# A change to a kernel

A Trainium2 kernel in Tile. Each change is traced through the code before it is run; then its result is given, and at the end why.

## The inputs

From the reference program:

~~~python
kernel_name = 'mk_conv_preact_d2_conv_nchw32_f4a4f8'
def setup_inputs(seed: int = 0):
    np.random.seed(seed)
    _w = jnp.asarray
    def _rec_inputs():
        import jax
        import jax.numpy as jnp
        _gk = jax.random.key(seed)
        x = 0.007807 + 0.1251 * jax.random.normal(jax.random.fold_in(_gk, 1), (32, 32, 128, 128), jnp.float32)
        return x
    x = _rec_inputs()
    def _L0_conv_setup():
        import jax, jax.numpy as jnp
        import numpy as np
        NUM_ITER = 5
        B_S, C, N_C = (32, 32, 128)
        key = jax.random.key(seed)
        X = jax.random.normal(key, (B_S, C, N_C, N_C), dtype=jnp.float32)
        A = jnp.einsum('bcij,bckj->bcik', X, X) / N_C
        A = A + 0.001 * jnp.eye(N_C, dtype=jnp.float32)
        return {'A': A}
    _L0_conv_all = _L0_conv_setup()
    _L0_conv_in = {k: v for k, v in _L0_conv_all.items() if k in ()}
    del _L0_conv_all
    def _L1_conv_setup():
        import jax, jax.numpy as jnp
        import numpy as np
        M1 = 32
        M2 = 32
        key = jax.random.key(seed)
        k1, k2, k3 = jax.random.split(key, 3)
        in_ch, out_ch = (32, 32)
        scale = 1.0 / (in_ch * out_ch)
        x = jax.random.normal(k1, (8, in_ch, 256, 256), dtype=jnp.float32)
        weights1 = scale * jax.random.uniform(k2, (in_ch, out_ch, M1, M2), dtype=jnp.float32)
        weights2 = scale * jax.random.uniform(k3, (in_ch, out_ch, M1, M2), dtype=jnp.float32)
        return {'x': x, 'weights1': weights1, 'weights2': weights2}
    _L1_conv_all = _L1_conv_setup()
    _L1_conv_in = {k: v for k, v in _L1_conv_all.items() if k in ('weights1', 'weights2', )}
    del _L1_conv_all
    return {
        "x": x,
        "L1_conv_weights1": _L1_conv_in["weights1"],
        "L1_conv_weights2": _L1_conv_in["weights2"],
    }
~~~

## The kernel

This version passes the check below.

~~~python
from contextlib import ExitStack
import concourse.bass as bass
import concourse.tile as tile
from concourse import mybir
from concourse.masks import make_identity
from concourse._compat import with_exitstack
F32 = mybir.dt.float32
AF = mybir.ActivationFunctionType
ALU = mybir.AluOpType
AX = mybir.AxisListType
PSUM = bass.MemoryType.PSUM
DRAM = bass.MemoryType.DRAM
P = 128
B = 32
C = 32
G = 16
LANES, LESS = 9, 5
FAR, NEAR = 27 / 9, 25 / 5
GROUPS = (20, 7, 3, 2)
QA = 3 + 12 ** (1 / 3)
QR = 2 * QA - 9
QD = 39 / QA
MS = 1 / QR
EYE = QD * MS * MS
QF = EYE / (36 / 16)
EYE_V = 3 * MS
EYE_Q = 36 / 39 * MS
QS = 16 / 39 * MS
TURNED = QS / MS
FIRST = GROUPS[0] - 1
MORE = FIRST * 8 + 6
NB = 8
EPS = 1e-5
K = 64
KK = 16
L = 32
T_FW = slice(0, 64)
T_FH = slice(64, 192)
T_IH = slice(192, 320)
T_IW = slice(320, 576)
T_COLS = 576
class InOrder:
    def __init__(self, tc):
        self.tensor, self.vector, self.scalar, self.gpsimd, self.sync = (
            Engine(tc, getattr(tc.nc, n)) for n in ("tensor", "vector", "scalar", "gpsimd", "sync")
        )
class Engine:
    def __init__(self, tc, engine):
        self.tc, self.engine = tc, engine
    def __getattr__(self, name):
        issue = getattr(self.engine, name)
        def issued(*args, **kw):
            return self.tc.keep_in_program_order(issue(*args, **kw))
        return issued
@with_exitstack
def conv_preact_kernel(
    ctx: ExitStack,
    tc: tile.TileContext,
    x: bass.AP,
    xt_in: bass.AP,
    xs_in: bass.AP,
    wk: bass.AP,
    table: bass.AP,
    out: bass.AP,
):
    nc = InOrder(tc)
    const = ctx.enter_context(tc.tile_pool(name="const", bufs=1))
    dram = ctx.enter_context(tc.tile_pool(name="dram", bufs=1, space=DRAM))
    tab = const.tile([P, T_COLS], F32, name="tab")
    nc.sync.dma_start(out=tab, in_=table)
    ident = const.tile([P, P], F32, name="ident")
    make_identity(tc.nc, ident)
    eye1 = const.tile([P, 1, P], F32, name="eye")
    nc.vector.tensor_scalar_mul(eye1[:, 0, :], ident, EYE)
    eye = eye1.to_broadcast([P, 4, P])
    eyes = []
    for n, f in (("v", EYE_V), ("q", EYE_Q), ("p", EYE_V * TURNED)):
        e = const.tile([P, 1, P], F32, name=f"eye_{n}")
        nc.vector.tensor_scalar_mul(e[:, 0, :], ident, f)
        eyes.append(e.to_broadcast([P, 4, P]))
    eye_v, eye_q, eye_p = eyes
    avg_mean = const.tile([P, P], F32, name="avg_mean")
    nc.vector.memset(avg_mean, -1.0 / 512)
    avg_v = const.tile([P, 1], F32, name="avg_v")
    nc.vector.memset(avg_v, 0.5 / (P * P))
    avg_0 = const.tile([P, 1], F32, name="avg_0")
    nc.vector.memset(avg_0, -P * P / 256)
    mid = [dram.tile([P, C, P], F32, name=f"mid{b}", tag=f"mid{b}") for b in range(B)]
    xs, od = [], []
    for i, n in enumerate(GROUPS):
        few = n <= NB
        shape = [KK // 2, P, n, 64] if few else [KK, P, B, 32]
        if i == len(GROUPS) - 1:
            od.append(dram.tile([4, KK, 16 * n, 64], F32, name=f"od{i}", tag=f"od{i}"))
            continue
        xs.append(dram.tile(shape, F32, name=f"xs{i}", tag=f"xs{i}"))
        shape = [KK, 4, 32, 8 * C] if few else [KK, 4, B, L * C]
        od.append(dram.tile(shape, F32, name=f"od{i}", tag=f"od{i}"))
    where = [(i, b) for i, n in enumerate(GROUPS) for b in range(n)]
    stp = ctx.enter_context(tc.tile_pool(name="stp", bufs=4))
    up = ctx.enter_context(tc.tile_pool(name="up", bufs=1))
    sp = ctx.enter_context(tc.tile_pool(name="sp", bufs=1))
    small = ctx.enter_context(tc.tile_pool(name="small", bufs=1))
    sets = ctx.enter_context(tc.tile_pool(name="sets", bufs=1))
    ps8 = ctx.enter_context(tc.tile_pool(name="ps8", bufs=8, space=PSUM))
    first = ExitStack()
    early = first.enter_context(tc.tile_pool(name="early", bufs=1, side="right"))
    modes = inv = None
    diags, plain = [], []
    def change():
        nonlocal modes, inv, early
        first.close()
        early = None
        modes = ctx.enter_context(tc.tile_pool(name="modes", bufs=1, side="right"))
        inv = ctx.enter_context(tc.tile_pool(name="inv", bufs=1, side="right"))
        for i in range(2):
            diags.append(modes.tile([P, 2048], F32, name=f"diag{i}"))
            plain.append(modes.tile([P, 1024], F32, name=f"plain{i}"))
    tail = False
    def page(name):
        return modes.tile([P, 1024], F32, tag="page", name=name, bufs=3)
    def bank():
        return ps8.tile([P, 4, P], F32, tag="ps", name="ps")
    def warm(n):
        ps = bank()
        for _ in range(n):
            nc.tensor.matmul(ps, ident, tab[:, 0:512], start=True, stop=True)
    def root(v, n, s):
        s0 = small.tile([P, n], F32, tag="root_0", name="root_0")
        nc.scalar.activation(s0, v, AF.Sqrt)
        yield
        q = small.tile([P, n], F32, tag="root_1", name="root_1")
        nc.vector.reciprocal(q, s0)
        nc.vector.tensor_mul(q, q, v)
        nc.vector.tensor_tensor(q, q, s0, ALU.add)
        nc.vector.tensor_scalar_mul(s, q, 0.5)
    def moments(st, ms, tag):
        n = st.shape[1]
        f = st.rearrange("p g (e t) -> p g e t", t=3)
        nc.vector.tensor_reduce(ms, f[:, :, :, 1], AX.X, ALU.add)
        yield from pause
        pm = bank()[:, 0, 0:n]
        nc.tensor.matmul(pm, avg_mean, ms, start=True, stop=True)
        nm = small.tile([P, n], F32, tag=f"{tag}_nm", name=f"{tag}_nm", bufs=2)
        nc.vector.tensor_scalar_mul(nm, pm, 2.0)
        d = small.tile([P, n, 2], F32, tag=f"{tag}_d", name=f"{tag}_d")
        nc.vector.tensor_tensor(
            d, f[:, :, :, 1], nm[:, :, None].to_broadcast([P, n, 2]), ALU.add
        )
        nc.vector.tensor_mul(d, d, d)
        nc.vector.scalar_tensor_tensor(d, d, 128.0, f[:, :, :, 2], ALU.mult, ALU.add)
        return nm, d
    pause = (None, None)
    def kept(issued):
        return issued
    def prep(bs, made):
        n = len(bs)
        nc_, ng = n * C, n * G
        first_b = bs[0]
        st = small.tile([P, ng, 6], F32, tag="a_st", name=f"a_st{first_b}", bufs=2)
        tiles = []
        parts = [(b, i) for b in bs for i in range(C // 4)]
        ahead = 3 if first_b else 8
        def load(k):
            b, i = parts[k]
            if first_b or i < 4:
                t = stp.tile([P, 2, 2 * P], F32, tag="xs", name=f"xs{b}_{i}")
            else:
                t = four("turn", True).rearrange("p (j c) x -> p j (c x)", j=2)
            src = xs_in[b, :, 2 * i : 2 * i + 2].rearrange("p g h c -> p g (h c)")
            kept(nc.scalar.dma_start(out=t, in_=src))
            tiles.append(t)
        for k in range(ahead):
            load(k)
        yield
        for k in range(len(parts)):
            for j in range(2):
                nc.vector.bn_stats(st[:, 2 * k + j, :], tiles[k][:, j, :])
            yield
            if k + ahead < len(parts):
                load(k + ahead)
        ms = small.tile([P, ng], F32, tag="a_ms", name=f"a_ms{first_b}")
        nm, d = yield from moments(st, ms, "a")
        yield from pause
        pq = bank()[:, 0, 0:nc_]
        nc.tensor.matmul(pq, avg_mean, d.rearrange("p g c -> p (g c)"), start=True, stop=True)
        if not first_b:
            warm(5)
        v = small.tile([P, nc_ + ng], F32, tag="a_v", name=f"a_v{first_b}")
        nc.vector.tensor_scalar_mul(v[:, 0:nc_], pq, -512 / (P * P))
        yield
        vg = small.tile([P, ng], F32, tag="a_vg", name=f"a_vg{first_b}")
        nc.vector.tensor_reduce(
            vg, v[:, 0:nc_].rearrange("p (g c) -> p g c", c=2), AX.X, ALU.add
        )
        nc.vector.tensor_scalar(v[:, nc_:], vg, 0.5, EPS, ALU.mult, ALU.add)
        yield
        s = small.tile([P, nc_ + ng], F32, tag="a_r_s", name=f"a_r_s{first_b}", bufs=2)
        yield from root(v, nc_ + ng, s)
        iv = small.tile([P, nc_ + ng], F32, tag="a_inv", name=f"a_inv{first_b}")
        nc.vector.reciprocal(iv, s)
        yield
        sc = small.tile([P, nc_], F32, tag="a_sc", name=f"a_sc{first_b}", bufs=2)
        nc.vector.tensor_scalar_mul(sc, iv[:, 0:nc_], MS / P)
        off = small.tile([P, ng, 2], F32, tag="a_off", name=f"a_off{first_b}", bufs=2)
        nc.vector.tensor_tensor(
            off,
            sc.rearrange("p (g c) -> p g c", c=2),
            nm[:, :, None].to_broadcast([P, ng, 2]),
            ALU.mult,
        )
        off = off.rearrange("p g c -> p (g c)")
        sn = small.tile([P, nc_], F32, tag="a_t_s", name=f"a_t_s{first_b}", bufs=3)
        for k, b in enumerate(bs):
            g, c = slice(k * G, k * G + G), slice(k * C, k * C + C)
            made[b] = (nm[:, g], sc[:, c], off[:, c], sn[:, c])
        yield
        nn = small.tile([P, ng, 2], F32, tag="a_d", name=f"a_n{first_b}")
        nc.vector.tensor_tensor(
            nn,
            s[:, 0:nc_].rearrange("p (g c) -> p g c", c=2),
            iv[:, nc_:, None].to_broadcast([P, ng, 2]),
            ALU.mult,
        )
        nn = nn.rearrange("p g c -> p (g c)")
        for far in sorted({is_far(b) for b in bs}):
            of = [k for k, b in enumerate(bs) if is_far(b) == far]
            c = slice(of[0] * C, of[-1] * C + C)
            f = EYE_Q * QS if far else EYE * QF
            nc.vector.tensor_scalar_mul(nn[:, c], nn[:, c], P * (1.5 / f) ** 2)
        yield
        yield from root(nn, nc_, sn)
        yield
    rooms = dict(b=(4, 6), xt=(10, 5), x=(3, 2), r=(4, 0), v=(3, 2), w=(3, 2), q=(4, 2))
    rooms.update(my=(4, 3), mb=(2, 4), t=(3, 2), y4=(2, 2), turn=(0, 4))
    turns = dict.fromkeys(rooms, 0)
    def four(tag, more):
        n, m = rooms[tag]
        shape = [P, 4, 2, P] if tag == "my" else [P, 4, P]
        if more:
            turns[tag] += 1
            if turns[tag] % (n + m) >= n:
                return early.tile(shape, F32, tag=tag + "_early", name=tag, bufs=m)
        return sets.tile(shape, F32, tag=tag, name=tag, bufs=n)
    def taken(ps, tag, more, f=1.0):
        t = four(tag, more)
        if f == 1.0:
            nc.scalar.copy(t, ps)
        else:
            nc.scalar.mul(t, ps, f)
        return t
    def plus(ps, f, t, tag, more):
        s = four(tag, more)
        nc.vector.scalar_tensor_tensor(s, ps, f, t, ALU.mult, ALU.add)
        return s
    def blocks(t):
        return t.rearrange("p c x -> p (c x)").rearrange("p (a c j) -> p a c j", a=4, c=4)
    def minus(eye, m, t):
        nc.gpsimd.tensor_tensor(t, eye, m, ALU.subtract)
        return t
    def products(lhsT, rhs):
        ps = bank()
        for j in range(4):
            nc.tensor.matmul(ps[:, j, :], lhsT[:, j], rhs[:, j], start=True, stop=True)
        return ps
    def transposed(t):
        ps = bank()
        for j in range(4):
            nc.tensor.transpose(ps[:, j, :], t[:, j, :], ident)
        return ps
    def is_far(b):
        return 0 < b < FIRST
    def has_more(b, g):
        return b * (C // 4) + g < MORE
    raw = {}
    def fetch(b, g):
        queue = nc.sync if is_far(b) else nc.scalar
        xt, t = four("xt", has_more(b, g)), four("b", has_more(b, g))
        kept(queue.dma_start(out=t, in_=x[b, :, 4 * g : 4 * g + 4, :]))
        kept(queue.dma_start(out=xt, in_=xt_in[b, :, 4 * g : 4 * g + 4, :]))
        raw[b, g] = xt, t
    norms = []
    def staged(b, g, nm, sc, off, sn):
        m = four("x", has_more(b, g))
        xt, mb = raw.pop((b, g))
        def on_scalar(t, x, offset, scale, c):
            c = slice(c, c + 1)
            kept(
                nc.scalar.activation(t, x, AF.Identity, bias=offset[:, c], scale=scale[:, c])
            )
        for j in range(4):
            c = 4 * g + j
            if j < 2 or not is_far(b):
                kept(
                    nc.gpsimd.tensor_scalar(
                        m[:, j, :],
                        xt[:, j, :],
                        nm[:, c // 2 : c // 2 + 1],
                        sc[:, c : c + 1],
                        ALU.add,
                        ALU.mult,
                    )
                )
            else:
                on_scalar(m[:, j, :], xt[:, j, :], off, sc, c)
            on_scalar(mb[:, j, :], mb[:, j, :], off, sc, c)
            yield
        v = minus(eye_v, mb, four("v", True)) if is_far(b) else None
        ready.append((xt, m, mb, v))
        yield
    def near_quartic(m, mb, more):
        v = plus(m, -QA * MS, products(mb, m), "v", more)
        yield
        r = four("r", more)
        nc.gpsimd.tensor_tensor(r, mb, eye, ALU.add)
        yield
        w = plus(transposed(v), 1.0, r, "w", more)
        yield from rest
        q = plus(products(v, w), QF / (16 * MS**4), eye, "q", more)
        yield from rest
        return q
    def turned(ps, more):
        t = four("turn", more)
        nc.vector.transpose(blocks(t), ps.rearrange("p c (i b) -> p b c i", b=4))
        return t
    def away(t):
        held = dram.tile([P, 512], F32, name="turn", tag="turn", bufs=12)
        kept(nc.sync.dma_start(out=held, in_=t.rearrange("p c x -> p (c x)")))
        return held
    def back(held, tag, more):
        t = four(tag, more)
        src = held.rearrange("(a i) (b x) -> (i b) a x", a=4, b=4)
        into = t.rearrange("p c x -> p (c x)").rearrange("p (a x) -> p a x", a=4)
        kept(nc.sync.dma_start(out=into, in_=src))
        return t
    def by_rows(t):
        return blocks(t).rearrange("p a c j -> p c a j")
    def far_quartic(m, mb, v, f, later, more):
        ps = products(m, mb)
        held = away(turned(ps, more))
        if later:
            yield
        nc.vector.scalar_tensor_tensor(v, ps, 1 / (9 * MS), v, ALU.mult, ALU.add)
        if not later:
            yield
        minus(eye_q, m, m)
        yield
        w = back(held, "w", more)
        yield
        yield from rest
        q = plus(products(v, by_rows(w)), 9 / (39 * MS**2 * f**2), m, "q", more)
        yield from rest
        return q
    rest = (None, None)
    def newton(g, sn, xt, m, mb, v, far, more):
        qf, et, eye_t = (QS, EYE_Q, eye_q) if far else (QF, EYE, eye)
        if far:
            q = yield from far_quartic(m, mb, v, 1.0, False, more)
        else:
            q = yield from near_quartic(m, mb, more)
        my = four("my", more)
        y = my[:, :, 0, :]
        nc.scalar.mul(y, products(q, mb if far else m), 1 / (MS * qf))
        yield from rest
        m = my[:, :, 1, :]
        ps = products(y, q) if far else products(q, y)
        if far:
            held = away(turned(ps, more))
            yield
            nc.scalar.mul(m, ps, MS / qf)
            yield
            mb = back(held, "mb", more)
            yield from rest
            yield from rest
            v = four("r", more)
            form = "p c (a j) -> p c a j"
            minus(eye_p.rearrange(form, a=4), by_rows(mb), v.rearrange(form, a=4))
            q = yield from far_quartic(m, by_rows(mb), v, TURNED, True, more)
            w, y4 = four("t", more), four("y4", more)
            nc.scalar.mul(w, products(q, by_rows(mb)), 1 / (MS * qf * TURNED))
            ps = products(q, y)
            for j in range(4):
                c = 4 * g + j
                nc.scalar.mul(y4[:, j, :], ps[:, j, :], sn[:, c : c + 1])
        else:
            nc.scalar.mul(m, ps, MS / qf)
            yield from rest
            mb = taken(transposed(m), "mb", more)
            yield from rest
            q = yield from near_quartic(m, mb, more)
            both = [bank().rearrange("p (j k) x -> p j k x", k=2) for _ in range(2)]
            for j in range(4):
                nc.tensor.matmul(both[j // 2][:, j % 2], q[:, j], my[:, j], start=True, stop=True)
            w, y4 = four("t", more), four("y4", more)
            for h in range(2):
                nc.scalar.mul(w[:, 2 * h : 2 * h + 2, :], both[h][:, :, 1, :], 1 / (MS * qf))
            for j in range(4):
                c = 4 * g + j
                nc.scalar.mul(y4[:, j, :], both[j // 2][:, j % 2, 0, :], sn[:, c : c + 1])
        yield from rest
        t = plus(products(w, q), -0.5 * et / (1.5 * qf), eye_t, "t", more)
        yield from rest
        ps = products(y4, t) if far else products(t, y4)
        nc.vector.tensor_tensor(xt, ps, xt, ALU.add)
        if not todo and lanes.count(None) == LANES - 1:
            warm(2)
        yield
    folds = {}
    settled = []
    def settle(b, g, st, xt):
        kept(nc.sync.dma_start(out=mid[b][:, 4 * g : 4 * g + 4, :], in_=xt))
        if g % 2 == 0:
            folds[b, g // 2] = sets.tile([P, 8, P], F32, tag="fold", name=f"fold{b}_{g}", bufs=3)
        f = folds[b, g // 2][:, 4 * (g % 2) : 4 * (g % 2) + 4, :]
        for half, op in enumerate((ALU.add, ALU.subtract)):
            nc.gpsimd.tensor_tensor(
                f[:, :, 64 * half : 64 * half + 64], xt[:, :, 0:64], xt[:, :, 64:128], op
            )
        for j in range(2):
            at = 8 * (g // 2 % 2) + 4 * (g // 4) + 2 * (g % 2) + j
            nc.vector.bn_stats(
                st[:, at, :], xt[:, 2 * j : 2 * j + 2, :].rearrange("p c h -> p (c h)")
            )
        settled.append(rounds)
        yield
    def forward(b, q, u):
        yield
        fs = [folds.pop((b, 2 * q + i)) for i in range(2)]
        ps = bank()
        out = ps.rearrange("p j x -> p (j x)").rearrange("p (c h) -> p c h", h=64)
        cos, sin = (slice(T_FW.start + 32 * i, T_FW.start + 32 * i + 32) for i in range(2))
        for i in (1, 0):
            rows = slice(64 * i + 32, 64 * i + 64)
            kept(
                nc.tensor.matmul(
                    out[rows, :, 1:64], tab[:, sin], fs[i][:, :, 65:128], start=True, stop=True
                )
            )
            rows = slice(64 * i, 64 * i + 32)
            kept(
                nc.tensor.matmul(out[rows], tab[:, cos], fs[i][:, :, 0:64], start=True, stop=True)
            )
        for i in (1, 0):
            rows = slice(64 * i + 32, 64 * i + 64)
            kept(
                nc.tensor.matmul(
                    out[rows, :, 0], tab[:, cos], fs[i][:, :, 64], start=True, stop=True
                )
            )
        nc.vector.transpose(
            u[:, q].rearrange("p c a l -> p (c a l)"), ps.rearrange("p j x -> p (j x)")
        )
        yield
    scales = {}
    def summed(b, st):
        mq = small.tile([P, 2, G], F32, tag="b_mq", name=f"b_mq{b}")
        _, d = yield from moments(st, mq[:, 0, :], "b")
        yield
        nc.vector.tensor_reduce(mq[:, 1, :], d, AX.X, ALU.add)
        wide = small.tile([P, 2, G, 2], F32, tag="b_wide", name=f"b_wide{b}")
        nc.vector.tensor_copy(wide, mq[:, :, :, None].to_broadcast([P, 2, G, 2]))
        wide = wide.rearrange("p k g c -> p k (g c)")
        yield from pause
        pv = bank()[:, 0, :]
        for i in range(4):
            rows = slice(C * i, C * i + C)
            nc.tensor.matmul(pv[rows, 0:1], wide[:, 1, :], avg_v, start=True, stop=True)
        nc.tensor.matmul(pv[0:C, 1:2], wide[:, 0, :], avg_0, start=True, stop=True)
        v = small.tile([P, 2], F32, tag="b_v", name=f"b_v{b}")
        nc.vector.tensor_scalar(v[:, 0:1], pv[:, 0:1], 1.0, EPS, ALU.mult, ALU.add)
        nc.vector.tensor_copy(v[0:C, 1:2], pv[0:C, 1:2])
        yield
        s = small.tile([P, 3], F32, tag="b_r", name=f"b_r{b}")
        nc.scalar.activation(s[:, 0:1], v[:, 0:1], AF.Sqrt)
        yield
        nc.vector.reciprocal(s[:, 1:2], s[:, 0:1])
        nc.vector.tensor_scalar(
            s[:, 2:3], v[:, 0:1], s[:, 1:2], s[:, 1:2], ALU.mult, ALU.mult
        )
        nc.vector.tensor_scalar(s[:, 2:3], s[:, 2:3], -0.5, 1.5, ALU.mult, ALU.add)
        r = small.tile([P, 1], F32, tag="b_inv", name=f"b_inv{b}")
        nc.vector.tensor_mul(r, s[:, 1:2], s[:, 2:3])
        scales[b] = v, r
        yield
    def spectrum(b, u):
        uv = u.rearrange("p q c a (t e l) -> p a e t (q c) l", e=2, l=4)
        ps = [bank() for _ in range(2)]
        for a in range(2):
            for i in range(2):
                for e in range(2):
                    rows = slice(64 * i, 64 * i + 64)
                    nc.tensor.matmul(
                        ps[i][64 * e : 64 * e + 64, 0:2, :],
                        tab[rows, T_FH.start + a * K : T_FH.start + (a + 1) * K],
                        uv[rows, a, e],
                        start=(a == 0),
                        stop=(a == 1),
                    )
        z = sp.tile([P, 4, P], F32, tag="sp", name="z", bufs=2)
        for i in range(2):
            nc.scalar.copy(
                z.rearrange("p t (l i c) -> p t l i c", i=2, c=G)[:, :, :, i, :],
                ps[i].rearrange("p a x -> p (a x)")[:, 0:256].rearrange(
                    "p (t c l) -> p t l c", c=G, l=4
                ),
            )
        yield
        v, r = scales.pop(b)
        ps = transposed(z)
        spec = sp.tile([P, 4, P], F32, tag="sp", name=f"spec{b}", bufs=2)
        spec = spec.rearrange("p a x -> p (a x)").rearrange("p (k q t) -> p k q t", q=4, t=8)
        nc.scalar.activation(
            spec.rearrange("p k q t -> p t (k q)"),
            ps.rearrange("p t (e k) -> p (t e) k", e=2),
            AF.Identity,
            scale=r,
        )
        yield
        nc.vector.scalar_tensor_tensor(
            spec[0:C, 0, 0, 0:1], v[0:C, 1:2], r[0:C], spec[0:C, 0, 0, 0:1], ALU.mult, ALU.add
        )
        yield
        i, j = where[b]
        if i == len(xs):
            for e, t in enumerate(diags):
                for l4 in range(4):
                    rows = slice(32 * l4, 32 * l4 + 32)
                    copy = nc.scalar.copy if l4 % 2 else nc.vector.tensor_copy
                    copy(
                        t.rearrange("p (m b l f) -> p m b l f", b=2, l=4, f=4)[rows, :, j, l4, :],
                        spec[rows, 8 * e : 8 * e + 8].rearrange("p k q (h f) -> p (k q h) f", f=4),
                    )
            if tail:
                warm(2)
            yield
            return
        kept(
            nc.sync.dma_start(
                out=xs[i][:, :, j, :].rearrange("k p m -> p k m"),
                in_=spec.rearrange("p (k e) q t -> p k (e q t)", e=KK // xs[i].shape[0]),
            )
        )
        yield
    def wide_products(i):
        n = GROUPS[i]
        wts = [t.rearrange("p (l q t o) -> p l q t o", l=4, q=4, t=4) for t in diags]
        xks = [t.rearrange("p (b m) -> p b m", b=B) for t in plain]
        def load(step):
            kk, h = divmod(step, 2)
            for l4 in range(4):
                rows = slice(32 * l4, 32 * l4 + 32)
                kept(nc.sync.dma_start(out=wts[h][rows, l4], in_=wk[kk, rows, h]))
            if not h:
                kept(nc.sync.dma_start(out=xks[kk % 2][:, 0:n, :], in_=xs[i][kk, :, 0:n, :]))
        def store(kk, om):
            kept(
                nc.sync.dma_start(
                    out=od[i][kk].rearrange("q b x -> (q b) x"),
                    in_=om,
                )
            )
        for t in diags + plain:
            nc.gpsimd.memset(t, 0.0)
        load(0)
        load(1)
        done = None
        for step in range(2 * KK):
            yield
            kk, h = divmod(step, 2)
            wt, xk = wts[h], xks[kk % 2]
            if not h:
                om = page(f"om{i}_{kk}")
            pm = bank()
            for t in range(4):
                for q in range(4):
                    nc.tensor.matmul(
                        pm[32 * q : 32 * q + 32, t, :],
                        xk[:, :, 8 * q + 4 * h + t],
                        wt[:, :, q, t, :],
                        start=True,
                        stop=True,
                    )
            nc.scalar.copy(
                om.rearrange("p (o l) -> p o l", l=L)[:, :, 16 * h : 16 * h + 16],
                pm.rearrange("p t (l o) -> p o (t l)", l=4),
            )
            if done and not h:
                store(*done)
            if h:
                done = kk, om
            if step + 2 < 2 * KK:
                load(step + 2)
        store(*done)
        yield
    def small_products(i):
        n = GROUPS[i]
        parts = [slice(32 * q, 32 * q + 4 * n) for q in range(4)] if n < NB else [slice(0, P)]
        size = 4 * n * 64
        xks = [
            t[:, size * j : size * j + size].rearrange("p (b m) -> p b m", m=64)
            for t in diags
            for j in range(2048 // size)
        ]
        wts = [t.rearrange("p (e q t o) -> p e q t o", e=2, q=4, t=4) for t in plain]
        def load_weights(kk):
            kept(nc.sync.dma_start(out=wts[kk % len(wts)], in_=wk[kk]))
        def load_spectra(k2):
            for l4 in range(4):
                rows = slice(32 * l4, 32 * l4 + 32)
                kept(
                    nc.sync.dma_start(
                        out=xks[k2 % len(xks)][rows, n * l4 : n * l4 + n, :],
                        in_=xs[i][k2, rows, 0:n, :],
                    )
                )
        def store(k2, om):
            for rows in parts:
                kept(
                    nc.sync.dma_start(
                        out=od[i][2 * k2 : 2 * k2 + 2].rearrange("e q b x -> (q b) e x")[rows],
                        in_=om.rearrange("p (e x) -> p e x", e=2)[rows],
                    )
                )
        for t in diags:
            nc.gpsimd.memset(t, 0.0)
        for kk in range(2):
            load_weights(kk)
        for k2 in range(len(xks)):
            load_spectra(k2)
        done = None
        for kk in range(KK):
            yield
            if kk % 2:
                yield
            k2, e = divmod(kk, 2)
            wt, xk = wts[kk % len(wts)], xks[k2 % len(xks)]
            if not e:
                pm = bank()
            for t in range(8):
                for q in range(4):
                    nc.tensor.matmul(
                        pm[32 * q : 32 * q + 4 * n, 2 * e + t // 4, 32 * (t % 4) : 32 * (t % 4) + 32],
                        xk[:, :, 32 * e + 8 * q + t],
                        wt[:, t // 4, q, t % 4, :],
                        start=True,
                        stop=True,
                    )
            if kk + len(wts) < KK:
                load_weights(kk + len(wts))
            if done and not e:
                store(*done)
            if e:
                om = page(f"om{i}_{k2}")[:, 0:512]
                for j, rows in enumerate(parts):
                    copy = nc.vector.tensor_copy if j % 2 else nc.scalar.copy
                    copy(om[rows], pm.rearrange("p a x -> p (a x)")[rows])
                done = k2, om
                if k2 + len(xks) < KK // 2:
                    load_spectra(k2 + len(xks))
        store(*done)
        if i == len(GROUPS) - 2:
            for t in diags:
                nc.gpsimd.memset(t, 0.0)
            for kk in range(2):
                load_weights(kk)
        yield
    def last_products(i):
        for e in range(2):
            load_input(B - GROUPS[i], e)
        for kk in range(KK):
            if kk % 4 == 0:
                yield
                om = page(f"om{i}_{kk}").rearrange("p (f s o) -> p s f o", f=4, s=8)
            if kk % 2 == 0:
                pm = bank()
            for h in range(2):
                if kk < 2:
                    wt = plain[kk][:, 512 * h : 512 * h + 512].rearrange("p (q x) -> p q x", q=4)
                else:
                    wt = late_wts[2 * kk - 4 + h]
                for q in range(4):
                    m = 8 * (kk % 8) + 2 * q + h
                    nc.tensor.matmul(
                        pm[32 * q : 32 * q + 32, 2 * (kk % 2) + h, :],
                        diags[kk // 8][:, 32 * m : 32 * m + 32],
                        wt[:, q, :],
                        start=True,
                        stop=True,
                    )
            if kk % 2:
                half = kk % 4 // 2
                copy = nc.vector.tensor_copy if half else nc.scalar.copy
                copy(
                    om[:, 4 * half : 4 * half + 4], pm.rearrange("p s (f o) -> p s f o", f=4)
                )
            if kk % 4 == 3:
                for f in range(4):
                    queue = nc.scalar if f % 2 else nc.sync
                    kept(
                        queue.dma_start(
                            out=od[i][f, kk - 3 : kk + 1].rearrange("k r x -> r k x"),
                            in_=om[f::4, :, f, :].rearrange("p (k h) o -> p k (h o)", h=2),
                        )
                    )
        warm(9)
        yield
    def weights():
        kinds = [("b", 2)] * 3 + [("x", 2), ("b", 4), ("x", 4), ("x", 10)]
        kinds += [("my", 11)] * 2 + [("r", 12)] * 3 + [("mb", 15)] * 2 + [("v", 15)] * 2
        kinds += [("w", 16)] * 2 + [("my", 16), ("r", 17), ("v", 18)] + [("q", 19)] * 3
        first = B * C // 4 - 10
        spare = []
        for half in range(4, 2 * KK):
            while not spare:
                if kinds and kinds[0][1] <= len(steps_of_last):
                    t = four(kinds.pop(0)[0], False)
                elif len(settled) > first and settled[first] < rounds - 4:
                    t = four("xt", False)
                    first += 1
                else:
                    yield
                    continue
                spare.extend([t] if len(t.shape) == 3 else [t[:, :, k, :] for k in range(2)])
            t = spare.pop(0)
            late_wts.append(t)
            kept(
                nc.sync.dma_start(
                    out=t, in_=wk[half // 2, :, half % 2].rearrange("p q t o -> p q (t o)")
                )
            )
            yield
    obs = {}
    yts = {}
    def load_products(b):
        if b < B and b not in obs:
            g, n = where[b]
            few = GROUPS[g] <= NB
            ob = page(f"or{b}") if few else inv.tile([P, 1024], F32, tag="ob", name=f"ob{b}", bufs=2)
            if g == len(GROUPS) - 1:
                pass
            elif few:
                src, dst = od[g][:, :, n : 4 * GROUPS[g] : GROUPS[g], :].rearrange("k q l x -> (k q) l x"), "p (l x) -> p l x"
            else:
                src, dst = od[g][:, :, n, :].rearrange("k q x -> (k q) x"), "p (l x) -> p (l x)"
            if g == len(GROUPS) - 1:
                src = od[g].rearrange("f k (q b l) x -> b f k q (l x)", q=4, l=4)[n]
                src, dst = src.rearrange("f k q x -> (k q) f x"), "p (l x) -> p l x"
            for e in range(2):
                kept(nc.sync.dma_start(out=ob[64 * e : 64 * e + 64].rearrange(dst, l=4), in_=src))
            obs[b] = ob
    def load_input(b, e):
        if b >= B or (b, e) in yts:
            return
        yts[b, e] = []
        for i in range(2):
            o = 16 * e + 8 * i
            turn = len(yts) + i
            if len(settled) == B * C // 4 and not folds and turn % 3 == 2:
                y = sets.tile([P, 8, P], F32, tag="fold", name=f"yt{b}_{o}", bufs=3)
            else:
                y = inv.tile([P, 8, P], F32, tag="yt", name=f"yt{b}_{o}", bufs=6)
            kept(nc.sync.dma_start(out=y, in_=mid[b][:, o : o + 8, :]))
            yts[b, e].append(y)
    stores = []
    def store():
        while stores:
            b, o, y = stores.pop(0)
            kept((nc.scalar if tail else nc.sync).dma_start(out=out[b, :, o : o + 8, :], in_=y))
    sums = []
    holding = []
    def unfold():
        while sums:
            b, o, y, d = sums.pop(0)
            engine = nc.vector if tail and o % 16 else nc.gpsimd
            for half, op in enumerate((ALU.subtract, ALU.add)):
                yh = y[:, :, 64 * half : 64 * half + 64]
                engine.tensor_tensor(yh, yh, d, op)
            stores.append((b, o, y))
    placed = {}
    def place(b):
        if GROUPS[where[b][0]] > NB:
            placed[b] = obs[b]
            return
        ob = placed[b] = inv.tile([P, 1024], F32, tag="ob", name=f"ob{b}", bufs=2)
        if where[b][0] == len(GROUPS) - 1:
            for h, copy in enumerate((nc.scalar.copy, nc.vector.tensor_copy)):
                copy(
                    ob.rearrange("p (o h f l) -> p h o f l", h=2, f=4, l=4)[:, h],
                    obs[b].rearrange("p (f l h o) -> p h o f l", f=4, l=4, h=2)[:, h],
                )
        else:
            nc.scalar.copy(
                ob.rearrange("p (o t l) -> p o t l", t=8, l=4),
                obs[b].rearrange("p (l t o) -> p o t l", l=4, t=8),
            )
    def inverse(b):
        more = where[b][1] < GROUPS[where[b][0]] - 1
        if b not in placed:
            load_products(b)
            if tail and more:
                load_products(b + 1)
            load_input(b, 0)
            yield
            place(b)
            if not tail:
                yield
        ob = placed.pop(b).rearrange("p (e j m) -> p e j m", e=2, j=4)
        if more:
            load_products(b + 1)
        pg = [bank() for _ in range(2)]
        for j in range(4):
            for e in range(2):
                rows = slice(64 * e, 64 * e + 64)
                nc.tensor.matmul(
                    pg[e][:, j, :], ob[rows, e, j, :], tab[rows, T_IH], start=True, stop=True
                )
        gts = []
        for e in range(2):
            gts.append(inv.tile([P, 4, P], F32, tag="gt", name=f"gt{b}_{e}", bufs=3))
            nc.scalar.copy(gts[e], pg[e])
        if tail and more:
            place(b + 1)
        store()
        load_input(b, 1)
        unfold()
        yield
        for e in range(2):
            store()
            py = [bank().rearrange("p j x -> p (j x)") for _ in range(4)]
            py = [p.rearrange("p (c x) -> p c x", c=4) for p in py]
            cos, sin = (slice(T_IW.start + P * i, T_IW.start + P * i + P) for i in range(2))
            for table, h in ((cos, slice(0, 65)), (sin, slice(65, 128))):
                for i in range(4):
                    rows = slice(32 * i, 32 * i + 32)
                    nc.tensor.matmul(
                        py[i][:, :, h],
                        tab[rows, table],
                        gts[e][rows, :, h],
                        start=True,
                        stop=True,
                    )
            d = page(f"d{b}_{e}").rearrange("p (c h) -> p c h", h=64)
            for i in range(2):
                for j in range(2):
                    n = 2 * (1 - i) + j
                    nc.scalar.copy(d[:, 4 * n : 4 * n + 4, :], py[n][:, :, 64:128])
                for j in range(2):
                    y = yts[b, e][i][:, 4 * j : 4 * j + 4, :]
                    y = y.rearrange("p c (s h) -> p c s h", s=2)
                    half = py[2 * i + j][:, :, None, 0:64].to_broadcast([P, 4, 2, 64])
                    nc.vector.tensor_tensor(y, half, y, ALU.add)
                unfold()
                sums.append((b, 16 * e + 8 * i, yts[b, e][i], d[:, 8 * i : 8 * i + 8, :]))
                if not i:
                    holding.append(b)
                    yield
                    holding.pop()
                    store()
            if e and more:
                load_input(b + 1, 0)
                if b + 1 not in placed:
                    place(b + 1)
            yield
        if not more:
            unfold()
            yield
            store()
    made = {}
    preps = []
    posts = []
    specs = []
    prods = []
    backs = []
    def step(queue):
        while queue and next(queue[0], queue) is queue:
            queue.pop(0)
    late_wts = []
    steps_of_last = []
    loads = []
    rounds = 0
    lanes = [None] * LANES
    due = 0
    todo = [(b, g) for b in range(B) for g in range(C // 4)]
    fetches = list(todo)
    stages = list(todo)
    ready = []
    ended = {}
    def stage():
        b, g = stages.pop(0)
        if g == 0:
            while b not in made:
                step(preps)
        while coming and (b, g) >= coming[0][0]:
            preps.append(prep(coming.pop(0)[1], made))
        norms.append(staged(b, g, *made[b]))
        if fetches:
            fetch(*fetches.pop(0))
    def end(b, g, xt):
        if g == 0:
            u = up.tile([P, 2, 8, 2, L], F32, tag="u", name=f"u{b}")
            st = small.tile([P, G, 6], F32, tag="b_st", name=f"b_st{b}", bufs=2)
            ended[b] = (u, st)
        u, st = ended[b]
        posts.append(settle(b, g, st, xt))
        if g == C // 4 - 1:
            posts.append(then(summed(b, st)))
        if g % 4 == 3:
            posts.append(forward(b, g // 4, u))
        if g == C // 4 - 1:
            posts.append(last(b, u))
    def then(following):
        specs.append(following)
        return
        yield
    def last(b, u):
        specs.append(spectrum(b, u))
        i, n = where[b]
        if n == GROUPS[i] - 1:
            specs.append(follow(i))
        return
        yield
    def follow(i):
        if i == len(GROUPS) - 1:
            prods.append(last_products(i))
        else:
            prods.append((small_products if GROUPS[i] <= NB else wide_products)(i))
        backs.append(finish(prods))
        for b in range(B):
            if where[b][0] == i:
                backs.append(inverse(b))
        yield
    def finish(queue):
        while queue:
            yield
    preps.append(prep([0], made))
    step(preps)
    coming = [((0, 0), [1])] + [((b - 2, 4 if b < FIRST else 2), [b, b + 1]) for b in range(2, B, 2)]
    fetch(*fetches.pop(0))
    stage()
    fetch(*fetches.pop(0))
    while todo or any(lanes) or posts or specs or prods or backs:
        tail = not todo and not any(lanes)
        if early and len(settled) >= MORE:
            change()
        for i in range(LANES):
            step(norms)
            step(loads)
            far = todo and is_far(todo[0][0])
            under_way = [is_far(lane[0]) for lane in lanes if lane]
            room = far or under_way.count(False) + 0.6 * under_way.count(True) < LESS
            if lanes[i] is None and todo and room and rounds >= due:
                due = max(due, rounds - 1) + (FAR if far else NEAR)
                while norms:
                    step(norms)
                b, g = todo.pop(0)
                xt = ready[0][0]
                lanes[i] = (b, g, xt, newton(g, made[b][3], *ready.pop(0), far, has_more(b, g)))
                if stages:
                    stage()
                if not todo:
                    loads.append(weights())
            if lanes[i] is not None:
                b, g, xt, steps = lanes[i]
                if (b, g) == (B - 1, C // 4 - 1):
                    steps_of_last.append(rounds)
                if next(steps, lanes) is lanes:
                    lanes[i] = None
                    end(b, g, xt)
            if i == 1 and (early or rounds % 2):
                step(preps)
            if i == 2 or tail:
                step(specs)
            if i == 3 or tail:
                step(posts)
            turn = rounds % 10 in (0, 3, 7)
            if i == 0 and not turn or tail:
                step(prods)
            if i == 0 and (turn or holding) or tail and not (posts or specs):
                step(backs)
        rounds += 1
def _order():
    import numpy as np
    return np.concatenate([np.arange(65), np.arange(127, 64, -1)])
def _table():
    import numpy as np
    k = np.concatenate([np.arange(32), np.arange(96, 128)]).reshape(4, KK).T.reshape(K)
    n = _order()
    row = 2 * np.pi * (np.outer(n, k) % P) / P
    col = 2 * np.pi * (np.outer(n, np.arange(L)) % P) / P
    t = np.zeros((P, T_COLS))
    t[:, T_FW] = np.concatenate([np.cos(col), np.sin(col)], 1)
    half = np.concatenate([np.cos(row), -np.sin(row)], 1)[0:64]
    half[0] = np.concatenate([k % 2 == 0, k % 2 == 1])
    half = half.reshape(2, 32, 2, K).transpose(2, 1, 0, 3).reshape(64, P)
    t[:, T_FH] = np.tile(half, (2, 1))
    half = np.concatenate([np.cos(row)[0:64], np.sin(row)[0:64]])
    half[0], half[64] = k % 2 == 0, -(k % 2)
    t[:, T_IH] = np.tile(half.T, (2, 1))
    t[:, T_IW] = np.tile(np.concatenate([np.cos(col).T, np.sin(col).T], 1) / (P * P), (4, 1))
    return t.astype(np.float32)
_OUT = (B, P, C, P)
def kernel(**inputs):
    import numpy as np
    import concourse.bacc as bacc
    from concourse.bass_utils import run_bass_kernel_spmd
    nc = bacc.Bacc("TRN2", target_bir_lowering=False, num_devices=1)
    order = _order()
    x = np.asarray(inputs["x"])[:, :, order][..., order]
    w = np.stack([np.asarray(inputs[f"L1_conv_weights{i}"]) for i in (1, 2)])
    w = w.reshape(2, 2, 2, 8, 2, 4, 4, 2, KK, 2, 4, 4)
    w = w.transpose(8, 11, 2, 1, 3, 9, 0, 7, 10, 4, 6, 5)
    arrays = {
        "in_x": np.ascontiguousarray(x.transpose(0, 2, 1, 3)),
        "in_xs": np.ascontiguousarray(
            x.transpose(0, 3, 1, 2).reshape(B, P, G, 2, P).transpose(0, 1, 2, 4, 3)
        ),
        "in_xt": np.ascontiguousarray(x.transpose(0, 3, 1, 2)),
        "in_wk": np.ascontiguousarray(w).reshape(KK, P, 2, 4, 4, C),
        "in_table": _table(),
    }
    aps = {
        n: nc.dram_tensor(n, a.shape, mybir.dt.from_np(a.dtype), kind="ExternalInput").ap()
        for n, a in arrays.items()
    }
    args = [aps[f"in_{n}"] for n in ("x", "xt", "xs", "wk", "table")]
    args.append(nc.dram_tensor("out", _OUT, F32, kind="ExternalOutput").ap())
    with tile.TileContext(nc) as tc:
        conv_preact_kernel(tc, *args)
    r = run_bass_kernel_spmd(nc, [arrays], core_ids=[0])
    out = np.empty((B, C, P, P), np.float32)
    out[:, :, order[:, None], order[None, :]] = r.results[0]["out"].transpose(0, 2, 3, 1)
    return out
~~~

## The check

Each version is built for the chip and then run in the instruction-level simulator with its race detector on. The run must end, and the outputs must be finite and agree with the reference within bounds. A version can fail by a data race, a semaphore race, a deadlock, NaN or inf, wrong values, a read of memory that it has not written, or a refusal by the build. The simulator fills memory that was never written with NaN and refuses most reads of bytes that still belong to an earlier tile. Tile gives a tile its slot at its first write; tiles of one tag take their slots in the order in which the code first writes them, while other ready work may be reordered; a deadlock over slots is found when the kernel is built. The race detector takes semaphore waits and drains, with what follows from them, as order. Queue order serves between TensorE's matmuls and transposes, except in the row-tile case below; on another engine it does not order a compute instruction's write after an earlier compute instruction's read, whatever the distance. It also counts as data races, when nothing orders them, two engines on one PSUM bank and 32-partition quadrant, reads included; two matmuls from different row tiles of one tiling mode into one bank and quadrant; and two Pool instructions in which different Q7 cores both read or both write the same 16 partitions, the cores being counted from each operand's start partition. A wait on an engine's compute instruction covers its earlier compute instructions. Most reads of SBUF or PSUM bytes last written under another tensor's name are refused, padding included.

## Change 1, to the kernel above

~~~diff
--- before.py
+++ after.py
@@ -97,7 +97,7 @@
         shape = [KK, 4, 32, 8 * C] if few else [KK, 4, B, L * C]
         od.append(dram.tile(shape, F32, name=f"od{i}", tag=f"od{i}"))
     where = [(i, b) for i, n in enumerate(GROUPS) for b in range(n)]
-    stp = ctx.enter_context(tc.tile_pool(name="stp", bufs=4))
+    stp = ctx.enter_context(tc.tile_pool(name="stp", bufs=6))
     up = ctx.enter_context(tc.tile_pool(name="up", bufs=1))
     sp = ctx.enter_context(tc.tile_pool(name="sp", bufs=1))
     small = ctx.enter_context(tc.tile_pool(name="small", bufs=1))
@@ -160,7 +160,7 @@
         st = small.tile([P, ng, 6], F32, tag="a_st", name=f"a_st{first_b}", bufs=2)
         tiles = []
         parts = [(b, i) for b in bs for i in range(C // 4)]
-        ahead = 3 if first_b else 8
+        ahead = 5 if first_b else 8
         def load(k):
             b, i = parts[k]
             if first_b or i < 4:
@@ -231,7 +231,7 @@
         yield
         yield from root(nn, nc_, sn)
         yield
-    rooms = dict(b=(4, 6), xt=(10, 5), x=(3, 2), r=(4, 0), v=(3, 2), w=(3, 2), q=(4, 2))
+    rooms = dict(b=(4, 6), xt=(10, 4), x=(3, 2), r=(3, 0), v=(3, 2), w=(3, 2), q=(3, 3))
     rooms.update(my=(4, 3), mb=(2, 4), t=(3, 2), y4=(2, 2), turn=(0, 4))
     turns = dict.fromkeys(rooms, 0)
     def four(tag, more):
@@ -274,7 +274,7 @@
         return b * (C // 4) + g < MORE
     raw = {}
     def fetch(b, g):
-        queue = nc.sync if is_far(b) else nc.scalar
+        queue = nc.sync if b else nc.scalar
         xt, t = four("xt", has_more(b, g)), four("b", has_more(b, g))
         kept(queue.dma_start(out=t, in_=x[b, :, 4 * g : 4 * g + 4, :]))
         kept(queue.dma_start(out=xt, in_=xt_in[b, :, 4 * g : 4 * g + 4, :]))
@@ -309,10 +309,10 @@
         ready.append((xt, m, mb, v))
         yield
     def near_quartic(m, mb, more):
-        v = plus(m, -QA * MS, products(mb, m), "v", more)
-        yield
         r = four("r", more)
         nc.gpsimd.tensor_tensor(r, mb, eye, ALU.add)
+        v = plus(m, -QA * MS, products(mb, m), "v", more)
+        yield
         yield
         w = plus(transposed(v), 1.0, r, "w", more)
         yield from rest
@@ -706,8 +706,8 @@
         yield
     def weights():
         kinds = [("b", 2)] * 3 + [("x", 2), ("b", 4), ("x", 4), ("x", 10)]
-        kinds += [("my", 11)] * 2 + [("r", 12)] * 3 + [("mb", 15)] * 2 + [("v", 15)] * 2
-        kinds += [("w", 16)] * 2 + [("my", 16), ("r", 17), ("v", 18)] + [("q", 19)] * 3
+        kinds += [("my", 11)] * 2 + [("r", 12)] * 2 + [("mb", 15)] * 2 + [("v", 15)] * 2
+        kinds += [("w", 16)] * 2 + [("my", 16), ("r", 17), ("v", 18), ("y4", 19)] + [("q", 19)] * 2 + [("q", 21)]
         first = B * C // 4 - 10
         spare = []
         for half in range(4, 2 * KK):
~~~

### Trace

1. Hunks in order.
- `stp` `bufs` 4→6 (tag `xs`, 2048 B a partition).
- `ahead` 3→5 for every prep but the first.
- `rooms`: `xt` (10,5)→(10,4), `r` (4,0)→(3,0), `q` (4,2)→(3,3).
- `fetch`: images 19 to 31 move from the scalar queue to sync.
- `near_quartic`: `r` is made before `v`, one step earlier; the yield count is unchanged.
- `weights`: one `r` fewer, one `y4` added, last `q` at 21.

2. Space. `stp` gains 4096 B; `sets` loses 2048 (`r`) and 2048 (`q`). The left side is unchanged. `early` loses 2048 (`xt`) and gains 2048 (`q`). The total is unchanged, so the build has the same room.

3. `stp` slots. Does prefetch outrun six? After `bn_stats` on part k, `load(k + ahead)` leaves k+1..k+5 live, five tiles. The first prep puts only `i < 4` into `stp`. `step(preps)` advances one generator until it ends, so two preps never overlap. Closed.

4. `xt`, 14 slots during the far phase. Three fetches precede the first lane, so starting lane k fetches k+3. That tile needs lane k-11's slot. With `LANES` 9, lane k-9 has already ended; k-11 ended about six rounds before it, and `settle` runs once per round. Its DMA, Pool folds and `bn_stats` are therefore earlier in the code. Later lanes use ten `sets` slots with about five near lanes. Closed.

5. Near steps of one lane: `r`,`v` 1; `w` 3; `q` 5; `my` 7; product 9; `mb` 11; `r`,`v` 13; `w` 15; `q` 17; `y4` 19; `t` 21; final product 23. `r` lives over offsets 0–2 and 12–14. At a gap of 5 these are residues 0–2 and 2–4, at most two live against three slots.

6. Far `r`: made at step 16, last read by `products(v, by_rows(w))` at step 21, offsets 15–20. Starts are 3 rounds apart, so two are live. Could the far-to-near change exceed three? Take the last far start at -4 and the first near start N1 at 0. Far lives are then 2–7, 5–10, 8–13, 11–16. `room` needs at most four far lanes for the third near start, near round 12. There N1's second `r` and the third near lane's first `r` meet two far tiles: four against three.

7. Is that a cycle? The fourth `r` write waits on Pool for the far matmul of round 13. That matmul needs `v` and `w`, made rounds earlier, and TensorE work before it. A new lane's `m` is drained by `while norms:` before its own `r`; a fold issued after the wait reaches `forward`'s matmul two rounds later; `minus(eye_q, m, m)` is read four rounds later. The blocked `r` itself is read by `w` at step 15, round 14. Nothing found before the release needs the blocked write. It is a short stall.

8. `q`. Near lives are steps 5–9 and 17–21 (`products(w, q)`), two live against three. Far lives are 6–10 and 21–25, four live at two allocations per three rounds; the 3/3 rotation returns to a group long after its readers. Closed.

9. `weights` holds its tiles until the last products. `steps_of_last` grows before the lane's step, and the next `step(loads)` follows it. At 12 two `r` are taken and one is left for step 13. `y4` has two slots: the last lane's is live, and the previous lane, four or five rounds ahead, has read its own at step 23. The list still offers 27 pieces beside the `xt` tiles, and `[P,4,P]` fits `wt[:, q, :]`.

10. `fetch` on sync. Near tag `b` has four slots: k, k+1, k+2 and the new k+3. Lane k-1 released its tile rounds before. The DMA waits only on earlier instructions, and the destination's readers follow through Tile's semaphores.

11. The swapped Pool add reads `mb` before anything overwrites it: `staged` or `taken` wrote it, and the matmul only reads it. All operands are SBUF tiles, legal for Pool; the Trainium skill's PSUM page bars only PSUM operands there.

12. Forecast: no certain fault found. The riskiest point is the three-slot `r` at the far-to-near change, closed by the far `products(v, by_rows(w))`, which releases a slot before any dependent of the blocked write. A slot deadlock is the remaining possibility.

Verdict before the run: it passes the check (chance of passing: 82 in 100).

### Result

The version passed the check. It also gave the right result on a Trainium2 chip.

## Why change 1 passed

A near version deadlocked:

~~~text
DeadlockException: Deadlock detected!
Tile r_36830 (needed by I-36831, InstTensorTensor from kernel.py::53) is waiting for a slot of tag 'r' (without tag= or offset=, a tile's tag is its name) of pool 'sets' (bufs=3); all of that tag's slots are held by r_36824, r_36826, r_36828.
Tile mb_36894 (needed by I-36895, InstDMACopy from kernel.py::53) is waiting for a slot of tag 'mb' (without tag= or offset=, a tile's tag is its name) of pool 'sets' (bufs=2); all of that tag's slots are held by mb_36802, mb_36892.
If the tiles on a line above must be live at the same time, raise bufs= for their tag or give some of them another tag.
  line 1027, in kernel: with tile.TileContext(nc) as tc:
~~~

From that version to this one:

~~~diff
--- before.py
+++ after.py
@@ -707,6 +707,6 @@
     def weights():
         kinds = [("b", 2)] * 3 + [("x", 2), ("b", 4), ("x", 4), ("x", 10)]
-        kinds += [("my", 11)] * 2 + [("r", 12)] * 3 + [("mb", 15)] * 2 + [("v", 15)] * 2
-        kinds += [("w", 16)] * 2 + [("my", 16), ("y4", 19), ("v", 18)] + [("q", 19)] * 2 + [("q", 21)]
+        kinds += [("my", 11)] * 2 + [("r", 12)] * 2 + [("mb", 15)] * 2 + [("v", 15)] * 2
+        kinds += [("w", 16)] * 2 + [("my", 16), ("r", 17), ("v", 18), ("y4", 19)] + [("q", 19)] * 2 + [("q", 21)]
         first = B * C // 4 - 10
         spare = []
~~~

It holds because the last lane still finds a free `r` slot at its second quartic. `weights` takes tiles that `late_wts` keeps until `last_products`, so a slot it takes does not come back in time. The change cuts `r` in `sets` to 3. The last lane makes its first `r` at step 1 and its second at step 13, where `w = plus(transposed(v), 1.0, r, "w", more)` reads it at step 15. `[("r", 12)] * 2` leaves one of three slots for step 13.

The near version kept `[("r", 12)] * 3` with three slots. Its message names `r_36830`, needed by an `InstTensorTensor`, with the slots held by `r_36824`, `r_36826`, `r_36828`. These are likely three weight tiles and the last lane's Pool add. `last_products` comes only after the lanes, so the slots never return. The second line, for `mb_36894`, likely follows: `mb_36802`, probably the last lane's, is read by the blocked add.

The rule is from the message: tiles live at once must fit `bufs`. The kernel before the change took three `r` at 12 as well, protected by its fourth slot, `r=(4, 0)`. A deadlock found while building gives no program, so that version reached no chip.

The trace in hindsight. Step 9 decided it: two `r` taken at 12, one left for step 13. The list has three `r` and 24 tiles in all, which would give 27 weight pieces if all were taken, since each of three `my` gives two.

Step 12 named the far-to-near change as the riskiest point; the near version broke instead at the end, which step 9 had closed. Step 7 argued that four `r` against three there is only a stall; the pass settles that the build finds no slot deadlock in this version, not that the stall occurs. The chip run is reported separately and gave the right result.

To carry over. When a tag loses a slot, recount every place that takes its tiles and keeps them to the end: here the late weight tiles must leave the last lane one `r` slot until its last read.
